# Reordering of the per-chunk step schedule (PHASE, LAST, TAIL) and moving the output step Y one phase earlier

A Trainium2 kernel in raw Bass, reviewed for correctness before it was run.

## The reference

~~~python
import numpy as np
import jax
import jax.numpy as jnp
def _softmax(x, axis=-1):
    return jax.nn.softmax(x, axis=axis)
def _gelu(x):
    return jax.nn.gelu(x, approximate=True)
def _silu(x):
    return jax.nn.silu(x)
def _sigmoid(x):
    return jax.nn.sigmoid(x)
def _layernorm(x, axis=-1, eps=1e-05):
    m = jnp.mean(x, axis=axis, keepdims=True)
    v = jnp.var(x, axis=axis, keepdims=True)
    return (x - m) / jnp.sqrt(v + eps)
def _scatter_add(tgt, idx, src, axis=0):
    return tgt.at[idx].add(src)
def _segment_sum(src, seg, n):
    return jax.ops.segment_sum(src, seg, n)
kernel_name = 'mk_dlrm_tower_d1_rec_r8_4ed4d6'
def setup_inputs(seed: int=0):
    np.random.seed(seed)
    _w = jnp.asarray
    def _rec_inputs():
        import jax
        import jax.numpy as jnp
        _tk = jax.random.key(seed)
        ids = jnp.stack([jax.random.randint(jax.random.fold_in(_tk, 200 + f), (2048,), 0, v, jnp.int32) for f, v in enumerate([12500, 1000, 1250, 1000, 1000, 1000, 1000, 12500, 12500, 125000, 1000, 1250, 1000, 12500, 1000, 1250, 1000, 1000, 12500, 12500, 1000, 12500, 12500, 1000, 1250, 1000])], axis=1)
        tbl_0 = 0.05 * jax.random.normal(jax.random.fold_in(_tk, 500 + 0), (12500, 128), jnp.float32)
        tbl_1 = 0.05 * jax.random.normal(jax.random.fold_in(_tk, 500 + 1), (1000, 128), jnp.float32)
        tbl_2 = 0.05 * jax.random.normal(jax.random.fold_in(_tk, 500 + 2), (1250, 128), jnp.float32)
        tbl_3 = 0.05 * jax.random.normal(jax.random.fold_in(_tk, 500 + 3), (1000, 128), jnp.float32)
        tbl_4 = 0.05 * jax.random.normal(jax.random.fold_in(_tk, 500 + 4), (1000, 128), jnp.float32)
        tbl_5 = 0.05 * jax.random.normal(jax.random.fold_in(_tk, 500 + 5), (1000, 128), jnp.float32)
        tbl_6 = 0.05 * jax.random.normal(jax.random.fold_in(_tk, 500 + 6), (1000, 128), jnp.float32)
        tbl_7 = 0.05 * jax.random.normal(jax.random.fold_in(_tk, 500 + 7), (12500, 128), jnp.float32)
        tbl_8 = 0.05 * jax.random.normal(jax.random.fold_in(_tk, 500 + 8), (12500, 128), jnp.float32)
        tbl_9 = 0.05 * jax.random.normal(jax.random.fold_in(_tk, 500 + 9), (125000, 128), jnp.float32)
        tbl_10 = 0.05 * jax.random.normal(jax.random.fold_in(_tk, 500 + 10), (1000, 128), jnp.float32)
        tbl_11 = 0.05 * jax.random.normal(jax.random.fold_in(_tk, 500 + 11), (1250, 128), jnp.float32)
        tbl_12 = 0.05 * jax.random.normal(jax.random.fold_in(_tk, 500 + 12), (1000, 128), jnp.float32)
        tbl_13 = 0.05 * jax.random.normal(jax.random.fold_in(_tk, 500 + 13), (12500, 128), jnp.float32)
        tbl_14 = 0.05 * jax.random.normal(jax.random.fold_in(_tk, 500 + 14), (1000, 128), jnp.float32)
        tbl_15 = 0.05 * jax.random.normal(jax.random.fold_in(_tk, 500 + 15), (1250, 128), jnp.float32)
        tbl_16 = 0.05 * jax.random.normal(jax.random.fold_in(_tk, 500 + 16), (1000, 128), jnp.float32)
        tbl_17 = 0.05 * jax.random.normal(jax.random.fold_in(_tk, 500 + 17), (1000, 128), jnp.float32)
        tbl_18 = 0.05 * jax.random.normal(jax.random.fold_in(_tk, 500 + 18), (12500, 128), jnp.float32)
        tbl_19 = 0.05 * jax.random.normal(jax.random.fold_in(_tk, 500 + 19), (12500, 128), jnp.float32)
        tbl_20 = 0.05 * jax.random.normal(jax.random.fold_in(_tk, 500 + 20), (1000, 128), jnp.float32)
        tbl_21 = 0.05 * jax.random.normal(jax.random.fold_in(_tk, 500 + 21), (12500, 128), jnp.float32)
        tbl_22 = 0.05 * jax.random.normal(jax.random.fold_in(_tk, 500 + 22), (12500, 128), jnp.float32)
        tbl_23 = 0.05 * jax.random.normal(jax.random.fold_in(_tk, 500 + 23), (1000, 128), jnp.float32)
        tbl_24 = 0.05 * jax.random.normal(jax.random.fold_in(_tk, 500 + 24), (1250, 128), jnp.float32)
        tbl_25 = 0.05 * jax.random.normal(jax.random.fold_in(_tk, 500 + 25), (1000, 128), jnp.float32)
        _rk = jax.random.fold_in(_tk, 7)
        r_dense_features = -0.000520686 + 1.00062 * jax.random.normal(jax.random.fold_in(_rk, 101), (2048, 128), jnp.float32)
        W_top1 = 0.0405887 * jax.random.normal(jax.random.fold_in(_tk, 801), (607, 512), jnp.float32)
        W_top2 = 0.0441942 * jax.random.normal(jax.random.fold_in(_tk, 802), (512, 256), jnp.float32)
        W_top3 = 0.0625 * jax.random.normal(jax.random.fold_in(_tk, 803), (256, 1), jnp.float32)
        b_top1 = jnp.zeros((512,), jnp.float32)
        b_top2 = jnp.zeros((256,), jnp.float32)
        return (r_dense_features, ids, tbl_0, tbl_1, tbl_2, tbl_3, tbl_4, tbl_5, tbl_6, tbl_7, tbl_8, tbl_9, tbl_10, tbl_11, tbl_12, tbl_13, tbl_14, tbl_15, tbl_16, tbl_17, tbl_18, tbl_19, tbl_20, tbl_21, tbl_22, tbl_23, tbl_24, tbl_25, W_top1, b_top1, W_top2, b_top2, W_top3)
    r_dense_features, ids, tbl_0, tbl_1, tbl_2, tbl_3, tbl_4, tbl_5, tbl_6, tbl_7, tbl_8, tbl_9, tbl_10, tbl_11, tbl_12, tbl_13, tbl_14, tbl_15, tbl_16, tbl_17, tbl_18, tbl_19, tbl_20, tbl_21, tbl_22, tbl_23, tbl_24, tbl_25, W_top1, b_top1, W_top2, b_top2, W_top3 = _rec_inputs()
    def _L0_rec_setup():
        import jax, jax.numpy as jnp
        import numpy as np
        B, F, D = (2048, 26, 128)
        key = jax.random.key(seed)
        k1, k2 = jax.random.split(key)
        dense_features = jax.random.normal(k1, (B, D), dtype=jnp.float32)
        sparse_values = jax.random.normal(k2, (B, F, D), dtype=jnp.float32)
        return {'dense_features': dense_features, 'sparse_values': sparse_values}
    _L0_rec_all = _L0_rec_setup()
    _L0_rec_in = {k: v for k, v in _L0_rec_all.items() if k in ()}
    del _L0_rec_all
    return {'r_dense_features': r_dense_features, 'ids': ids, 'tbl_0': tbl_0, 'tbl_1': tbl_1, 'tbl_2': tbl_2, 'tbl_3': tbl_3, 'tbl_4': tbl_4, 'tbl_5': tbl_5, 'tbl_6': tbl_6, 'tbl_7': tbl_7, 'tbl_8': tbl_8, 'tbl_9': tbl_9, 'tbl_10': tbl_10, 'tbl_11': tbl_11, 'tbl_12': tbl_12, 'tbl_13': tbl_13, 'tbl_14': tbl_14, 'tbl_15': tbl_15, 'tbl_16': tbl_16, 'tbl_17': tbl_17, 'tbl_18': tbl_18, 'tbl_19': tbl_19, 'tbl_20': tbl_20, 'tbl_21': tbl_21, 'tbl_22': tbl_22, 'tbl_23': tbl_23, 'tbl_24': tbl_24, 'tbl_25': tbl_25, 'W_top1': W_top1, 'b_top1': b_top1, 'W_top2': W_top2, 'b_top2': b_top2, 'W_top3': W_top3}
def reference(r_dense_features, ids, tbl_0, tbl_1, tbl_2, tbl_3, tbl_4, tbl_5, tbl_6, tbl_7, tbl_8, tbl_9, tbl_10, tbl_11, tbl_12, tbl_13, tbl_14, tbl_15, tbl_16, tbl_17, tbl_18, tbl_19, tbl_20, tbl_21, tbl_22, tbl_23, tbl_24, tbl_25, W_top1, b_top1, W_top2, b_top2, W_top3):
    import jax
    import jax.numpy as jnp
    def _L0_rec_ref(dense_features, sparse_values):
        import jax, jax.numpy as jnp
        import numpy as np
        B, F, D = (2048, 26, 128)
        sd = jnp.einsum('bfd,bd->bf', sparse_values, dense_features)
        ss = jnp.einsum('bfd,bgd->bfg', sparse_values, sparse_values)
        iu, ju = jnp.triu_indices(F, k=1)
        pairs = ss[:, iu, ju]
        return jnp.concatenate([dense_features, sd, pairs], axis=1)
    e = jnp.stack([tbl_0[ids[:, 0]], tbl_1[ids[:, 1]], tbl_2[ids[:, 2]], tbl_3[ids[:, 3]], tbl_4[ids[:, 4]], tbl_5[ids[:, 5]], tbl_6[ids[:, 6]], tbl_7[ids[:, 7]], tbl_8[ids[:, 8]], tbl_9[ids[:, 9]], tbl_10[ids[:, 10]], tbl_11[ids[:, 11]], tbl_12[ids[:, 12]], tbl_13[ids[:, 13]], tbl_14[ids[:, 14]], tbl_15[ids[:, 15]], tbl_16[ids[:, 16]], tbl_17[ids[:, 17]], tbl_18[ids[:, 18]], tbl_19[ids[:, 19]], tbl_20[ids[:, 20]], tbl_21[ids[:, 21]], tbl_22[ids[:, 22]], tbl_23[ids[:, 23]], tbl_24[ids[:, 24]], tbl_25[ids[:, 25]]], axis=1)
    z = _L0_rec_ref(r_dense_features, e)
    z = z.reshape(z.shape[0], -1)
    h = jnp.concatenate([z, r_dense_features], axis=1)
    h = jnp.maximum(h @ W_top1 + b_top1, 0.0)
    h = jnp.maximum(h @ W_top2 + b_top2, 0.0)
    y = h @ W_top3
    return y
_drawn_inputs = setup_inputs
def setup_inputs(seed=0):
    import zlib
    import numpy as np
    out = dict(_drawn_inputs(seed))
    spreads = {'b_top1': (0.0, 0.1), 'b_top2': (0.0, 0.1)}
    factors = {}
    for name, (base, spread) in spreads.items():
        noise = np.random.default_rng([zlib.crc32(name.encode()), seed]).standard_normal(out[name].shape)
        drawn = base * np.exp(spread * noise) if base else spread * noise
        out[name] = jnp.asarray(drawn.astype(out[name].dtype))
    for name, factor in factors.items():
        out[name] = (out[name] * factor).astype(out[name].dtype)
    return out
~~~

## The kernel before

This version passed the check below.

~~~python
from contextlib import ExitStack
from itertools import accumulate
import concourse.bass as bass
from concourse import mybir
B, F, D = 2048, 26, 128
H1, H2 = 512, 256
NPAIR = F * (F - 1) // 2
ONE_HOT = (1, 3, 4, 5, 6, 10, 12, 14, 16, 17)
ROWS = 1000
GATHERED = tuple(f for f in range(F) if f not in ONE_HOT)
NO, NG = len(ONE_HOT), len(GATHERED)
COLUMNS = GATHERED + ONE_HOT
CH = 256
NCH = B // CH
TILES = CH // 128
GROUPS = CH // 4
FW = F + 1
KT = 8
KP = ROWS // KT
SPLIT = KP // 16 * 16
TILE_W = 128 * FW
ET_TILES = 3
PHASE = (
    "T0 O5 Y0 G4 G5 O6 G6 G7 T1 O7 D0 D1 D2 O8 T2 X0 D3 D4 D5 D6 D7 D8 O9 T3 Z0 K0 O0 T4 G0 G1 O1 G2 G3 Z1 T5 O2 K1 "
    "T6 Z2 O3 K2 T7 O4 M0").split()
LAST = (
    "T0 O5 Y0 G4 G5 O6 G6 G7 T1 O7 D0 D1 D2 O8 T2 X0 D3 D4 D5 D6 D7 D8 O9 T3 Z0 K0 T4 G0 G1 G2 G3 Z1 T5 K1 "
    "Z2 K2 T6 M0 y0 T7").split()
TAIL = (
    "G4 G5 G6 G7 D0 D1 D2 D3 D4 D5 D6 D7 D8 X0 Z0 K0 Z1 K1 Z2 K2 M0 y0").split()
AHEAD = 5
MOVES = ("SSSS",) * 9
LAST_MOVES = ("SSAA", "SSAP", "SSAA", "SSAP", "SSAA", "SSAP", "SSAA", "SSAP", "SSAA")
G_STEPS = 8
def later(kind, n):
    if kind == "O" and n < AHEAD:
        return 1
    if kind in "Y":
        return -2
    return -1 if kind in "DZXKMYy" or kind == "G" and n >= G_STEPS // 2 else 0
PLAN = [(step[0].upper(), p + later(step[0], int(step[1:])), int(step[1:])) for p in range(-1, NCH + 1)
        for step in (PHASE if p < NCH - 1 else LAST if p < NCH else TAIL)
        if 0 <= p + later(step[0], int(step[1:])) < NCH]
SIZES = (4, 4, 4, 4)
FIELD_AT = list(accumulate(SIZES, initial=0))
TR_TABLES = max(SIZES)
TR_HALF = len(SIZES)
TR_SLOTS = TILES * TR_HALF
PAIRS = (NO + 1) // 2
G_BANKS = 4
G_GROUPS = GROUPS // G_BANKS
ID_RING = 2
OH_RING = 12
ROW_RING = 6
STAGES = 5
def ends_pair(n):
    return n % 2 == 1 or n == NO - 1
STARTED = [x for x in PLAN if x[0] == "T" or x[0] == "O" and x[2] % 2 == 0]
SLOT = {x: i for i, x in enumerate(STARTED)}
EMPTIED = {(kind, c, n - n % 2 if kind == "O" else n): i for i, (kind, c, n) in enumerate(
    x for x in PLAN if x[0] == "T" or x[0] == "O" and ends_pair(x[2]))}
BLOCKS = ((6, 4, 0, 0), (14, 4, 0, 80), (10, 4, 1, 0), (0, 2, 1, 64), (22, 2, 1, 116), (24, 2, 1, 124),
          (2, 2, 2, 0), (4, 2, 2, 48), (18, 4, 2, 92))
KZ = 3
ZW = KZ * 128
W_READY = 1 + 2 * (KZ + 2)
BIAS_ROW = ZW - 1
QUARTERS = 4
ET_BANKS = 4
LANDED = [16 * QUARTERS * sum(block[2] == part for block in BLOCKS) for part in range(KZ)]
def z_inputs():
    rows = [-1] * ZW
    for i0, n, part, at in BLOCKS:
        for j in range(i0 + 1, FW):
            for i in range(i0, i0 + n):
                r = part * 128 + at + (j - i0 - 1) * n + i - i0
                if j == F:
                    rows[r] = D + COLUMNS[i]
                elif j > i:
                    a, b = sorted((COLUMNS[i], COLUMNS[j]))
                    rows[r] = D + F + a * (F - 1) - a * (a - 1) // 2 + b - a - 1
    return rows
def rows_use(c, n):
    i = c * TR_SLOTS + n
    landed = sum(16 * SIZES[j % TR_HALF] for j in range(i % ROW_RING, i + 1, ROW_RING))
    return i % ROW_RING, landed
def wait(eng, sem, value):
    if value > 0:
        eng.wait_ge(sem, value)
def dlrm_tower(nc, dense_t, ids_gather, ids_one_hot, tables, w1_dense, w1_z, w2, b2, w3, out):
    f32, f32r, i32 = mybir.dt.float32, mybir.dt.float32r, mybir.dt.int32
    ALU, ACT = mybir.AluOpType, mybir.ActivationFunctionType
    ctx = ExitStack()
    with ctx:
        def sb(name, shape, dt=f32):
            return ctx.enter_context(nc.sbuf_tensor(name, shape, dt))
        def banks(name, n):
            return [ctx.enter_context(nc.psum_tensor(f"{name}{i}", [128, 512], f32)) for i in range(n)]
        def sem(name):
            return ctx.enter_context(nc.semaphore(name))
        ident = sb("ident", [128, 128])
        first_row = sb("first_row", [128, 1])
        table_hi = sb("table_hi", [128, NO, KT, D], f32r)
        table_lo = sb("table_lo", [128, NO, KT, D], f32r)
        idx = sb("idx", [128, NCH * TILES * NG], i32)
        rows = sb("rows", [128, ROW_RING, TR_TABLES, D])
        idb = sb("idb", [128, ID_RING, 2, CH], i32)
        one_hot = sb("one_hot", [128, OH_RING, CH], f32r)
        xt = [sb(f"xt{i}", [128, CH]) for i in range(2)]
        et = sb("et", [128, ET_TILES * TILE_W])
        gram = sb("gram", [128, GROUPS * F])
        zt_raw = sb("zt_raw", [128, KZ, CH])
        x_parts = [sb(f"x_{part}", [128, CH], f32r) for part in ("hi", "lo")]
        zt_parts = [sb(f"zt_{part}", [128, KZ, CH], f32r) for part in ("hi", "lo")]
        h1_parts = [sb(f"h1_{part}", [128, H1 // 128, CH], f32r) for part in ("hi", "lo")]
        h2 = sb("h2", [128, H2 // 128, CH])
        y = h2[0:1, 0, :]
        spare = et[:, (ET_TILES - 1) * TILE_W:]
        raw = sb("raw", [128, 1024])
        W = KT * D
        staging = [spare[:, i * W:(i + 1) * W] for i in range(3)] + \
            [raw[:, i * W:(i + 1) * W] for i in range(STAGES - 4)] + [gram[:, 0:W]]
        table = [staging[n % STAGES].rearrange("p (k d) -> p k d", k=KT) for n in range(NO)]
        flat_h2, flat_z = [t[:, :, :].rearrange("p a b -> p (a b)") for t in (h2, zt_raw)]
        w1_raw = [flat_h2, flat_z[:, 0:H1], raw[:, 0:H1], spare[:, W:W + H1]]
        w1_again = raw[:, H1:2 * H1]
        w2_raw = spare[:, 0:W]
        w1_parts = [sb(f"w1_{part}", [128, 1 + KZ, H1], f32r) for part in ("hi", "lo")]
        w2_parts = [sb(f"w2_{part}", [128, H1 // 128, H2], f32r) for part in ("hi", "lo")]
        w3s = sb("w3s", [128, H2 // 128])
        b2s = sb("b2s", [128, H2 // 128])
        et_ps = banks("et_ps", ET_BANKS)
        g_ps = banks("g_ps", 2)
        m_ps = banks("m_ps", 2)
        idx_in = [sem(f"idx_in{i}") for i in range(2)]
        idb_in = [sem(f"idb_in{i}") for i in range(ID_RING)]
        table_in = [sem(f"table_in{n}") for n in range(NO)]
        xt_in = [sem(f"xt_in{i}") for i in range(2)]
        w_in = [sem(f"w_in{i}") for i in range(KZ + 3)]
        consts = sem("consts")
        table_hi_done = sem("table_hi_done")
        table_lo_done = sem("table_lo_done")
        w_ready = sem("w_ready")
        one_set = sem("one_set")
        z_in = [sem(f"z_in{n}") for n in range(KZ)]
        z_in_late = [sem(f"z_in_late{n}") for n in range(KZ)]
        g_cleared = sem("g_cleared")
        rows_in = [sem(f"rows_in{j}") for j in range(ROW_RING)]
        oh_ready = sem("oh_ready")
        oh_used = sem("oh_used")
        t_done = sem("t_done")
        et_copied = sem("et_copied")
        xt_copied = sem("xt_copied")
        g_done = sem("g_done")
        g_copied = sem("g_copied")
        zt_hi_done = sem("zt_hi_done")
        zt_split = sem("zt_split")
        x_hi_done = sem("x_hi_done")
        x_split = sem("x_split")
        h1_sums = sem("h1_sums")
        h1_hi_done = sem("h1_hi_done")
        h1_split = sem("h1_split")
        h2_sums = sem("h2_sums")
        h2_done = sem("h2_done")
        y_sums = sem("y_sums")
        y_copied = sem("y_copied")
        y_out = sem("y_out")
        waits_apart = sem("waits_apart")
        block = ctx.enter_context(nc.Block())
        def apart(eng):
            eng.sem_inc(waits_apart, 1)
        def et_tile(tile):
            return et[:, tile % ET_TILES * TILE_W:(tile % ET_TILES + 1) * TILE_W]
        def et_fields(tile, f, n):
            return et_tile(tile).rearrange("d (b f) -> d f b", f=FW)[:, f:f + n, :]
        def move_block(eng, c, n, quarters, landed=z_in):
            i0, width, part, at = BLOCKS[n]
            for q in quarters:
                src = gram[32 * q + i0 + 1:32 * q + FW, i0 * GROUPS:(i0 + width) * GROUPS]
                dst = zt_raw[at:at + width * (F - i0), part, q * GROUPS:(q + 1) * GROUPS]
                eng.dma_start(dst, src.rearrange("j (i g) -> j i g", i=width)).then_inc(landed[part], 16)
        def quarters_of(engine, c, n):
            return [q for q in range(QUARTERS) if (MOVES if c < NCH - 1 else LAST_MOVES)[n][q] == engine]
        def landed_late(part):
            return sum(16 * len(quarters_of("P", NCH - 1, n)) for n, block in enumerate(BLOCKS) if block[2] == part)
        def await_gram(eng, c):
            eng.wait_ge(g_copied, (c + 1) * G_BANKS)
            eng.wait_ge(one_set, 1)
            wait(eng, zt_split, c * KZ)
        @block.sync
        def _(sp):
            def load_ids(pair):
                c, i = divmod(pair, PAIRS)
                before, half = divmod(pair - ID_RING, PAIRS)
                wait(sp, oh_ready, (before * NO + min(2 * half + 2, NO)) * KT)
                n = min(2, NO - 2 * i)
                src = ids_one_hot[c:c + 1, 2 * i:2 * i + n, :]
                sp.dma_start(idb[:, pair % ID_RING, 0:n, :], src.broadcast_to([128, n, CH]))\
                    .then_inc(idb_in[pair % ID_RING], 16)
            def load_dense(c):
                wait(sp, xt_copied, c - 1)
                wait(sp, x_split, c - 1)
                sp.dma_start(xt[c % 2][:, :], dense_t[:, c * CH:(c + 1) * CH]).then_inc(xt_in[c % 2], 16)
            first = TILES * NG
            sp.dma_start(idx[:, 0:first], ids_gather[:, 0:first]).then_inc(idx_in[0], 16)
            load_ids(0)
            for n, f in enumerate(ONE_HOT):
                if n >= STAGES:
                    sp.wait_ge(table_lo_done, n - STAGES + 1)
                src = tables[f].rearrange("(p k) d -> p k d", k=KT)
                sp.dma_start(table[n][0:SPLIT], src[0:SPLIT]).then_inc(table_in[n], 16)
                sp.dma_start(table[n][SPLIT:KP], src[SPLIT:KP]).then_inc(table_in[n], 16)
                if n == 1:
                    load_ids(1)
                if n == 4:
                    load_dense(0)
                if n in (5, 7, NO - 1):
                    load_ids({5: 2, 7: 3}.get(n, PAIRS - 1))
            loaded = PAIRS
            sp.dma_start(idx[:, first:], ids_gather[:, first:]).then_inc(idx_in[1], 16)
            load_dense(1)
            sp.wait_ge(table_lo_done, 9)
            sp.dma_start(w1_raw[0], w1_dense[0:D, :]).then_inc(w_in[0], 16)
            sp.dma_start(w1_again, w1_dense[D:, :]).then_inc(w_in[0], 16)
            for k in range(KZ):
                sp.dma_start(w1_raw[1 + k], w1_z[k * 128:(k + 1) * 128, :]).then_inc(w_in[1 + k], 16)
            sp.dma_start(w2_raw.rearrange("p (k n) -> p k n", n=H2), w2.rearrange("(k p) n -> p k n", p=128))\
                .then_inc(w_in[KZ + 1], 16)
            sp.dma_start(b2s[:, :], b2).then_inc(w_in[KZ + 2], 16)
            sp.dma_start(w3s[:, :], w3).then_inc(w_in[KZ + 2], 16)
            for kind, c, n in PLAN:
                if kind == "O" and ends_pair(n):
                    pair = c * PAIRS + n // 2 + ID_RING
                    if loaded <= pair < NCH * PAIRS:
                        load_ids(pair)
                        if pair % PAIRS == 0 and pair // PAIRS >= 2:
                            load_dense(pair // PAIRS)
                if kind == "D":
                    if n == 0:
                        await_gram(sp, c)
                    move_block(sp, c, n, quarters_of("S", c, n))
        @block.gpsimd
        def _(pool):
            nc.gpsimd.memset(ident[:, :], 0.0).then_inc(consts, 1)
            nc.gpsimd.iota(first_row[:, :], [[0, 1]], base=0, channel_multiplier=KT,
                           allow_small_or_imprecise_dtypes=True).then_inc(consts, 1)
            pool.wait_ge(consts, 2)
            nc.gpsimd.affine_select(out=ident[:, :], in_=ident[:, :], compare_op=ALU.not_equal, fill=1.0,
                                    base=0, pattern=[[-1, 128]], channel_multiplier=1).then_inc(consts, 1)
            pool.wait_ge(idx_in[0], 16)
            for i in range(NCH * TR_SLOTS):
                if i == TR_SLOTS:
                    pool.wait_ge(idx_in[1], 16)
                wait(pool, t_done, i - ROW_RING + 1)
                apart(pool)
                tile, j = divmod(i, TR_HALF)
                for n in range(SIZES[j]):
                    k = FIELD_AT[j] + n
                    nc.gpsimd.indirect_dma_start(
                        out=rows[:, i % ROW_RING, n, :], out_offset=None, in_=tables[GATHERED[k]],
                        in_offset=bass.IndirectOffsetOnAxis(idx[:, tile * NG + k:tile * NG + k + 1], 0))\
                        .then_inc(rows_in[i % ROW_RING], 16)
            await_gram(pool, NCH - 1)
            for n in range(len(BLOCKS)):
                move_block(pool, NCH - 1, n, quarters_of("P", NCH - 1, n), z_in_late)
        @block.scalar
        def _(act):
            def table_hi_part(n):
                act.wait_ge(table_in[n], 32)
                nc.scalar.copy(table_hi[0:KP, n], table[n][0:KP]).then_inc(table_hi_done, 1)
            for n in range(STAGES):
                table_hi_part(n)
            for kind, c, n in PLAN:
                if kind == "O" and n == 0:
                    wait(act, g_done, (c - 1) * G_BANKS + G_BANKS // 2)
                    if c == 1:
                        act.wait_ge(table_lo_done, NO)
                        act.wait_ge(w_ready, W_READY)
                    act.wait_ge(xt_in[c % 2], (c // 2 + 1) * 16)
                    for t in range(TILES):
                        last = nc.scalar.copy(et_fields(TILES * c + t, F, 1)[:, 0, :].rearrange("d (q g) -> d q g", q=4),
                                              xt[c % 2][:, :].rearrange("d (q t g) -> d t q g", q=4, t=TILES)[:, t])
                    last.then_inc(xt_copied, 1)
                if kind == "O" and ends_pair(n):
                    act.wait_ge(oh_used, (c * NO + n + 1) * KT)
                    held = n % 2 + 1
                    src = et_ps[SLOT["O", c, n - n % 2] % ET_BANKS][:, 0:held * CH]\
                        .rearrange("d (f t b) -> d t f b", f=held, t=TILES)
                    for t in range(TILES):
                        last = nc.scalar.copy(et_fields(TILES * c + t, NG + n - n % 2, held), src[:, t])
                    last.then_inc(et_copied, 1)
                if kind == "O" and c == 0 and n + STAGES < NO:
                    table_hi_part(n + STAGES)
                if kind == "T":
                    act.wait_ge(t_done, c * TR_SLOTS + n + 1)
                    tile, j = divmod(c * TR_SLOTS + n, TR_HALF)
                    src = et_ps[SLOT["T", c, n] % ET_BANKS][:, 0:SIZES[j] * 128]
                    nc.scalar.copy(et_fields(tile, FIELD_AT[j], SIZES[j]),
                                   src.rearrange("d (f b) -> d f b", f=SIZES[j])).then_inc(et_copied, 1)
                if kind == "G" and n % 2 == 1:
                    bank = n // 2
                    act.wait_ge(g_done, c * G_BANKS + bank + 1)
                    if c == 0 and n == 1:
                        act.wait_ge(table_lo_done, NO)
                    if c > 0 and n == 1:
                        for part in range(KZ):
                            act.wait_ge(z_in[part], c * LANDED[part])
                    dst = gram[:, :].rearrange("p (f g) -> p g f", f=F)[:, bank * G_GROUPS:(bank + 1) * G_GROUPS, :]
                    src = g_ps[bank % 2][:, 0:G_GROUPS * F].rearrange("p (g f) -> p g f", f=F)
                    nc.scalar.copy(dst, src).then_inc(g_copied, 1)
                if kind == "D":
                    if n == 0:
                        await_gram(act, c)
                    move_block(act, c, n, quarters_of("A", c, n))
                if kind == "Z":
                    late = landed_late(n) if c == NCH - 1 else 0
                    wait(act, z_in_late[n], late)
                    act.wait_ge(z_in[n], (c + 1) * LANDED[n] - late)
                    if c == 0:
                        act.wait_ge(w_ready, W_READY)
                    wait(act, h1_sums, 2 * c)
                    nc.scalar.copy(zt_parts[0][:, n, :], zt_raw[:, n, :]).then_inc(zt_hi_done, 1)
                if kind == "K" and n == KZ - 1:
                    if c == 0:
                        act.wait_ge(w_ready, W_READY)
                        act.wait_ge(w_in[KZ + 2], 32)
                    wait(act, h2_sums, c)
                    for half in range(2):
                        act.wait_ge(h1_sums, 2 * c + half + 1)
                        nc.scalar.activation(h1_parts[0][:, 2 * half:2 * half + 2, :],
                                             m_ps[half][:, :].rearrange("p (m b) -> p m b", m=2), ACT.Relu)\
                            .then_inc(h1_hi_done, 1)
                if kind == "M":
                    act.wait_ge(h2_sums, c + 1)
                    wait(act, y_out, c * 16)
                    for m in range(2):
                        last = nc.scalar.activation(h2[:, m, :], m_ps[0][:, m * CH:(m + 1) * CH], ACT.Relu,
                                                    bias=b2s[:, m:m + 1])
                    last.then_inc(h2_done, 1)
                if kind == "Y":
                    act.wait_ge(y_sums, c + 1)
                    nc.scalar.copy(y, m_ps[1][0:1, 0:CH]).then_inc(y_copied, 1)
                    act.wait_ge(y_copied, c + 1)
                    act.dma_start(out[:, c * CH:(c + 1) * CH], y).then_inc(y_out, 16)
            act.wait_ge(y_out, NCH * 16)
        @block.vector
        def _(dve):
            for bank in g_ps:
                nc.vector.memset(bank[:, 0:G_GROUPS * F], 0.0).then_inc(g_cleared, 1)
            def split_parts(parts, src, hi_done, count, done):
                hi, lo = parts
                nc.vector.tensor_copy(hi, src).then_inc(hi_done, 1)
                dve.wait_ge(hi_done, count)
                nc.vector.tensor_tensor(lo, src, hi.bitcast(f32), ALU.subtract).then_inc(done, 1)
            def table_lo_part(n):
                dve.wait_ge(table_hi_done, n + 1)
                nc.vector.tensor_tensor(table_lo[0:KP, n], table[n][0:KP], table_hi[0:KP, n].bitcast(f32),
                                        ALU.subtract).then_inc(table_lo_done, 1)
            def build(unit):
                c, n = divmod(unit, NO)
                pair = c * PAIRS + n // 2
                if n % 2 == 0:
                    dve.wait_ge(idb_in[pair % ID_RING], (pair // ID_RING + 1) * 16)
                for k in range(KT):
                    at = unit * KT + k
                    wait(dve, oh_used, at - OH_RING + 1)
                    nc.vector.tensor_scalar(one_hot[0:KP, at % OH_RING, :], idb[0:KP, pair % ID_RING, n % 2, :],
                                            first_row[0:KP, 0:1], float(k), ALU.subtract, ALU.is_equal)\
                        .then_inc(oh_ready, 1)
                if unit + 1 < NO:
                    table_lo_part(unit + 1)
            def split_weights(k):
                if k == 0:
                    dve.wait_ge(w_in[0], 32)
                    nc.vector.tensor_tensor(w1_raw[0], w1_raw[0], w1_again, ALU.add).then_inc(w_ready, 1)
                    dve.wait_ge(w_ready, 1)
                else:
                    dve.wait_ge(w_in[k], 16)
                if k <= KZ:
                    split_parts([t[:, k, :] for t in w1_parts], w1_raw[k], w_ready, 2 * k + 2, w_ready)
                else:
                    split_parts([t[:, :, :] for t in w2_parts], w2_raw.rearrange("p (k n) -> p k n", n=H2),
                                w_ready, 2 * k + 2, w_ready)
            nc.vector.memset(zt_raw[96:128, KZ - 1, :], 1.0).then_inc(one_set, 1)
            dve.wait_ge(consts, 3)
            table_lo_part(0)
            build(0)
            for kind, c, n in PLAN:
                if kind == "O" and c * NO + n + 1 < NCH * NO:
                    build(c * NO + n + 1)
                if kind == "G" and c == 0 and n < 4:
                    for k in ((0, 1), (2,), (3,), (4,))[n]:
                        split_weights(k)
                if kind == "G" and n == 7:
                    wait(dve, h1_sums, 2 * c)
                    dve.wait_ge(xt_in[c % 2], (c // 2 + 1) * 16)
                    split_parts([t[:, :] for t in x_parts], xt[c % 2][:, :], x_hi_done, c + 1, x_split)
                if kind == "Z":
                    dve.wait_ge(zt_hi_done, c * KZ + n + 1)
                    nc.vector.tensor_tensor(zt_parts[1][:, n, :], zt_raw[:, n, :], zt_parts[0][:, n, :].bitcast(f32),
                                            ALU.subtract).then_inc(zt_split, 1)
                if kind == "K" and n == KZ - 1:
                    for half in range(2):
                        dve.wait_ge(h1_hi_done, 2 * c + half + 1)
                        hi, lo = [t[:, 2 * half:2 * half + 2, :] for t in h1_parts]
                        nc.vector.scalar_tensor_tensor(lo, m_ps[half][:, :].rearrange("p (m b) -> p m b", m=2), 0.0,
                                                       hi.bitcast(f32), ALU.max, ALU.subtract).then_inc(h1_split, 1)
        @block.tensor
        def _(pe):
            pe.wait_ge(consts, 3)
            def first_layer(c, k):
                for m in range(4):
                    for a, b in ((0, 0), (1, 0), (0, 1)):
                        rhs = zt_parts[b][:, k - 1, :] if k else x_parts[b][:, :]
                        last = nc.tensor.matmul(m_ps[m // 2][:, m % 2 * CH:(m % 2 + 1) * CH],
                                                w1_parts[a][:, k, m * 128:(m + 1) * 128], rhs,
                                                start=k == m % 2 == 0 and (a, b) == (0, 0),
                                                stop=k == KZ and m % 2 == 1 and (a, b) == (0, 1))
                    if k == KZ and m % 2 == 1:
                        last.then_inc(h1_sums, 1)
            for kind, c, n in PLAN:
                if (kind == "T" or kind == "O" and n % 2 == 0) and SLOT[kind, c, n] >= ET_BANKS:
                    pe.wait_ge(et_copied, EMPTIED[STARTED[SLOT[kind, c, n] - ET_BANKS]] + 1)
                if kind == "T":
                    place, landed = rows_use(c, n)
                    ps = et_ps[SLOT["T", c, n] % ET_BANKS]
                    pe.wait_ge(rows_in[place], landed)
                    for k in range(SIZES[n % TR_HALF]):
                        last = nc.tensor.transpose(ps[:, k * 128:(k + 1) * 128], rows[:, place, k, :], ident[:, :])
                    last.then_inc(t_done, 1)
                if kind == "O":
                    ps = et_ps[SLOT["O", c, n - n % 2] % ET_BANKS]
                    for k in range(KT):
                        at = (c * NO + n) * KT + k
                        pe.wait_ge(oh_ready, at + 1)
                        for part in (table_hi, table_lo):
                            last = nc.tensor.matmul(ps[:, n % 2 * CH:(n % 2 + 1) * CH], part[0:KP, n, k, :],
                                                    one_hot[0:KP, at % OH_RING, :], start=k == 0 and part is table_hi,
                                                    stop=k == KT - 1 and part is table_lo)
                        last.then_inc(oh_used, 1)
                if kind == "G":
                    bank = n // 2
                    if c == 0 and n == 0:
                        pe.wait_ge(g_cleared, 2)
                    if n % (G_STEPS // 2) == 0:
                        slot = (n // (G_STEPS // 2) + 1) * TR_HALF - 1
                        pe.wait_ge(et_copied, max(EMPTIED["T", c, slot], EMPTIED["O", c, (NO - 1) // 2 * 2]) + 1)
                        pe.wait_ge(xt_copied, c + 1)
                    if n % 2 == 0:
                        wait(pe, g_copied, c * G_BANKS + bank - 1)
                    e = et_tile(TILES * c + n // (G_STEPS // 2))
                    for i in range(GROUPS // G_STEPS):
                        grp = n * GROUPS // G_STEPS + i
                        for q in range(4):
                            at, col = (32 * q + grp % 32) * FW, grp % G_GROUPS * F
                            last = nc.tensor.matmul(g_ps[bank % 2][32 * q:32 * q + FW, col:col + F], e[:, at:at + FW],
                                                    e[:, at:at + F], start=True, stop=True)
                    if n % 2 == 1:
                        last.then_inc(g_done, 1)
                if kind == "X":
                    if c == 0:
                        pe.wait_ge(w_ready, W_READY)
                    pe.wait_ge(x_split, c + 1)
                    wait(pe, h1_split, 2 * c)
                    wait(pe, y_copied, c)
                    first_layer(c, 0)
                if kind == "K":
                    pe.wait_ge(zt_split, c * KZ + n + 1)
                    first_layer(c, n + 1)
                if kind == "M":
                    for m in range(2):
                        for k in range(4):
                            if m == 0 and k == 0:
                                pe.wait_ge(h1_split, 2 * c + 1)
                            if m == 0 and k == 2:
                                pe.wait_ge(h1_split, 2 * c + 2)
                            for a, b in ((0, 0), (1, 0), (0, 1)):
                                last = nc.tensor.matmul(m_ps[0][:, m * CH:(m + 1) * CH],
                                                        w2_parts[a][:, k, m * 128:(m + 1) * 128],
                                                        h1_parts[b][:, k, :],
                                                        start=k == 0 and (a, b) == (0, 0),
                                                        stop=k == 3 and (a, b) == (0, 1))
                    last.then_inc(h2_sums, 1)
                if kind == "Y":
                    pe.wait_ge(h2_done, c + 1)
                    for k in range(H2 // 128):
                        last = nc.tensor.matmul(m_ps[1][0:1, 0:CH], w3s[:, k:k + 1], h2[:, k, :],
                                                start=k == 0, stop=k == H2 // 128 - 1)
                    last.then_inc(y_sums, 1)
def kernel(**inputs):
    import numpy as np
    import concourse.bacc as bacc
    from concourse.bass_utils import run_bass_kernel_spmd
    nc = bacc.Bacc("TRN2", target_bir_lowering=False, num_devices=1)
    arrays = {}
    def give(name, a):
        a = np.ascontiguousarray(a)
        arrays[name] = a
        return nc.dram_tensor(name, a.shape, mybir.dt.from_np(a.dtype), kind="ExternalInput").ap()
    ids = np.asarray(inputs["ids"])
    gather = ids[:, list(GATHERED)].reshape(NCH, QUARTERS, TILES, 32, NG).transpose(1, 3, 0, 2, 4)\
        .reshape(128, NCH * TILES * NG)
    one_hot = ids[:, list(ONE_HOT)].reshape(NCH, QUARTERS, TILES, 32, NO).transpose(0, 4, 2, 1, 3).reshape(NCH, NO, CH)
    w1 = np.asarray(inputs["W_top1"])
    z_rows = np.array(z_inputs())
    w1_z = np.zeros((ZW, H1), w1.dtype)
    w1_z[z_rows >= 0] = w1[z_rows[z_rows >= 0]]
    w1_z[BIAS_ROW] = np.asarray(inputs["b_top1"])
    args = [
        give("dense_t", np.asarray(inputs["r_dense_features"]).T),
        give("ids_gather", gather),
        give("ids_one_hot", one_hot),
        [give(f"tbl_{f}_in", np.asarray(inputs[f"tbl_{f}"])) for f in range(F)],
        give("w1_dense", np.concatenate([w1[:D], w1[D + F + NPAIR:]])),
        give("w1_z", w1_z),
        give("w2", np.asarray(inputs["W_top2"])),
        give("b2", np.asarray(inputs["b_top2"]).reshape(H2 // 128, 128).T),
        give("w3", np.asarray(inputs["W_top3"]).reshape(H2 // 128, 128).T),
    ]
    out = nc.dram_tensor("out", (1, B), mybir.dt.float32, kind="ExternalOutput").ap()
    dlrm_tower(nc, *args, out)
    r = run_bass_kernel_spmd(nc, [arrays], core_ids=[0])
    return r.results[0]["out"].reshape(B, 1)
~~~

## The change

The change reorders the steps that every engine but GpSimd walks through PLAN. The second-half Gram matmuls come near the start of a phase, and the moves, first-layer and second-layer steps of the previous chunk are spread between gathers and one-hot lookups. The output step Y now runs in the same phase as M of its chunk, so the separate `y0` spelling and the shift of -2 are dropped. The aim is a denser TensorE stream with shorter waits between layers.

~~~diff
--- before.py
+++ after.py
@@ -20,23 +20,23 @@
 SPLIT = KP // 16 * 16
 TILE_W = 128 * FW
 ET_TILES = 3
 PHASE = (
-    "T0 O5 Y0 G4 G5 O6 G6 G7 T1 O7 D0 D1 D2 O8 T2 X0 D3 D4 D5 D6 D7 D8 O9 T3 Z0 K0 O0 T4 G0 G1 O1 G2 G3 Z1 T5 O2 K1 "
-    "T6 Z2 O3 K2 T7 O4 M0").split()
+    "O5 G4 G5 G6 G7 T0 D0 D1 O6 D2 D3 X0 O7 D4 T1 D5 O8 D6 Z0 D7 K0 D8 T2 O9 O0 Z1 T3 K1 O1 G0 G1 Z2 T4 "
+    "K2 O2 G2 G3 T5 O3 M0 T6 O4 Y0 T7").split()
 LAST = (
-    "T0 O5 Y0 G4 G5 O6 G6 G7 T1 O7 D0 D1 D2 O8 T2 X0 D3 D4 D5 D6 D7 D8 O9 T3 Z0 K0 T4 G0 G1 G2 G3 Z1 T5 K1 "
-    "Z2 K2 T6 M0 y0 T7").split()
+    "O5 G4 G5 G6 G7 T0 D0 D1 O6 D2 D3 X0 O7 D4 T1 D5 O8 D6 Z0 D7 K0 D8 T2 O9 Z1 T3 K1 G0 G1 Z2 T4 K2 G2 "
+    "G3 T5 M0 T6 Y0 T7").split()
 TAIL = (
-    "G4 G5 G6 G7 D0 D1 D2 D3 D4 D5 D6 D7 D8 X0 Z0 K0 Z1 K1 Z2 K2 M0 y0").split()
+    "G4 G5 G6 G7 D0 D1 D2 D3 D4 D5 D6 D7 D8 X0 Z0 K0 Z1 K1 Z2 K2 M0 Y0").split()
 AHEAD = 5
 MOVES = ("SSSS",) * 9
 LAST_MOVES = ("SSAA", "SSAP", "SSAA", "SSAP", "SSAA", "SSAP", "SSAA", "SSAP", "SSAA")
 G_STEPS = 8
 def later(kind, n):
     if kind == "O" and n < AHEAD:
         return 1
-    if kind in "Y":
+    if kind in "":
         return -2
     return -1 if kind in "DZXKMYy" or kind == "G" and n >= G_STEPS // 2 else 0
 PLAN = [(step[0].upper(), p + later(step[0], int(step[1:])), int(step[1:])) for p in range(-1, NCH + 1)
         for step in (PHASE if p < NCH - 1 else LAST if p < NCH else TAIL)
~~~

## The check

The check is the build for the chip, then a run in the instruction-level simulator with its race detector on. The run must end, and the outputs must be finite and agree with the reference within bounds. The ways it can end:

A. it passes
B. a data race: two accesses to the same memory (SBUF, PSUM or DRAM) that nothing orders, a PSUM bank conflict among them
C. a semaphore race: a wait that different increments can meet, or an increment or clear that is not ordered with a wait and can change what the wait sees
D. deadlock or hang: instructions wait on each other for ever, whether the build finds the cycle, the simulator stops, or the run times out
E. NaN or inf turns up in an output or on the way
F. wrong values: finite, but they differ from the reference by more than the check allows
G. a read of memory that was never written or still holds another tile's data, or an access out of bounds
H. the build refuses the kernel: no space, an operand or instruction that the hardware rules do not allow, or a check of the builder such as low-precision accumulation
I. the chip stops the program with an error

## The review, before the run

**Shape of the schedule.** Each engine but GpSimd walks PLAN in order. In phase p, T, O5–O9 and G0–G3 belong to chunk p, and O0–O4 to chunk p+1. G4–G7, D, X, Z, K, M and now Y belong to chunk p-1. `kind in ""` is false for every real kind, so Y falls through to -1. Only the order changed; no wait in an engine body did.

**`et` tiles: the place that deserves the least trust.** There are three tile slots, and chunk c writes tiles 2c and 2c+1. Tile 2c+1 takes the slot of tile 2(c-1), which G0–G3 of chunk c-1 read. ScalarE protects this at O0 with `wait(act, g_done, (c - 1) * G_BANKS + G_BANKS // 2)`. At O0 of chunk 1 the value is 2. TensorE raises `g_done` only at odd G steps, so ScalarE stops there until G3 of chunk 0.

On TensorE, G0 of chunk 0 has `slot` = 3 and waits `et_copied` for `max(EMPTIED["T", c, slot], EMPTIED["O", c, (NO - 1) // 2 * 2]) + 1`. It therefore needs ScalarE's copy for T3 of chunk 0.

- The old PHASE had `O9 T3 Z0 K0 O0 T4 G0 G1 O1 G2 G3`. ScalarE copied T3 before it stopped at O0, and TensorE could reach G3 without further help from it.
- The new PHASE has `T2 O9 O0 Z1 T3 K1 O1 G0 G1 Z2 T4 K2 O2 G2 G3`. O0 of chunk 1 now precedes T3 of chunk 0.

Counting emptied banks in the new plan: O1=0, O3=1, O5=2, T0=3, O7=4, T1=5, T2=6, O9=7, T3=8. TensorE at G0 needs `et_copied` >= 9. ScalarE has issued eight increments when it reaches O0 of chunk 1, where it needs `g_done` >= 2 while the value is 0. The ninth copy sits behind that wait. Neither engine can move.

**Can another engine break the cycle?** No.
- `g_done` is raised only by TensorE and `et_copied` only by ScalarE.
- VectorE passes G0 and G1, then enters `build(13)` at O2 of chunk 1. At k=4 it needs `oh_used` >= 97, while TensorE has given 96.
- `w_ready` therefore also stays short of 11, which ScalarE would need next at the same O0.
- SyncE and GpSimd end up waiting on `g_copied` or `oh_ready`, and on `t_done`.

**Does TensorE really reach G0?** Yes. O0 of chunk 1 has slot 8 and needs slot 4 (O6, emptied at O7). T3 has slot 9 and needs slot 5 (T1). Both copies come before ScalarE's stop. O1 of chunk 1 continues an open bank, and VectorE has built its one-hot rows.

**Checked and found safe.**
- `et_ps` ring: at most one T starts between the two halves of any O pair, so no slot waits on a pair that closes later. Increments and `EMPTIED` indices follow the same PLAN order.
- Table staging in `spare`, `raw` and `gram`: nothing before O0 of chunk 1 changes which staging area is used, and the `table_lo_done` waits are intact.
- Y one phase earlier: TensorE waits `h2_done` c+1, and the preceding M waited `h1_split` 2c+2, so `m_ps[1]` is free. The next X waits `y_copied`, and the next M waits `y_out`.
- Gram banks: G2 needs `g_copied` >= 4c and G4 needs 4c+1, both raised earlier in the plan.
- `zt_raw`: the moves wait `zt_split` c*KZ, and Z waits the landed counts. Order within each part of a chunk is still D, Z, K, and M comes after them.
- LAST and TAIL contain no O0, so they add no cycle of this kind.
- Shapes, layouts, dtypes and split-precision arithmetic are untouched, and no new uninitialised read appears before the stop.

The stop comes in phase 0, before any output is written and before the reordered middle and last layers run.

Chances: A 2%, B 2%, C 1%, D 93%, E 0%, F 1%, G 0.5%, H 0.5%, I 0%.

Forecast: D

## The result

The version deadlocked.

~~~text
DeadlockException: Deadlock detected!
simulate(): machine quiescent with 13 timeline(s) still parked — deadlock:
  core 0 I-105: parked on SemWait { wait: SyncWait { sync_type: semaphore, id: 140, ant_name: Some("oh_ready"), wait_mode: sem_ge_imm, wait_value: Some(112), wait_reg: None }, receive_overhead_ns: 0 }
  core 0 I-1434: parked on SemWait { wait: SyncWait { sync_type: semaphore, id: 145, ant_name: Some("g_done"), wait_mode: sem_ge_imm, wait_value: Some(2), wait_reg: None }, receive_overhead_ns: 4 }
  core 0 I-2244: parked on SemWait { wait: SyncWait { sync_type: semaphore, id: 141, ant_name: Some("oh_used"), wait_mode: sem_ge_imm, wait_value: Some(97), wait_reg: None }, receive_overhead_ns: 7 }
  core 0 I-2246: parked on DeviceAcquire { device: Engine { engine: DVE, component: WAIT_STAGE }, role: OTHER, parts: DeviceParts { mask: 65535, mode: 0 } }
  core 0 I-2248: parked on DeviceAcquire { device: Engine { engine: DVE, component: WAIT_STAGE }, role: OTHER, parts: DeviceParts { mask: 65535, mode: 0 } }
  core 0 I-2250: parked on DeviceAcquire { device: Engine { engine: DVE, component: WAIT_STAGE }, role: OTHER, parts: DeviceParts { mask: 65535, mode: 0 } }
  core 0 I-2252: parked on DeviceAcquire { device: Engine { engine: DVE, component: WAIT_STAGE }, role: OTHER, parts: DeviceParts { mask: 65535, mode: 0 } }
  core 0 I-2254: parked on DeviceAcquire { device: Engine { engine: DVE, component: WAIT_STAGE }, role: OTHER, parts: DeviceParts { mask: 65535, mode: 0 } }
  core 0 I-2256: parked on DeviceAcquire { device: Engine { engine: DVE, component: WAIT_STAGE }, role: OTHER, parts: DeviceParts { mask: 65535, mode: 0 } }
  core 0 I-2258: parked on DeviceAcquire { device: Engine { engine: DVE, component: WAIT_STAGE }, role: OTHER, parts: DeviceParts { mask: 65535, mode: 0 } }
  core 0 I-2260: parked on DeviceAcquire { device: Engine { engine: DVE, component: WAIT_STAGE }, role: OTHER, parts: DeviceParts { mask: 65535, mode: 0 } }
  core 0 I-3786: parked on SemWait { wait: SyncWait { sync_type: semaphore, id: 143, ant_name: Some("et_copied"), wait_mode: sem_ge_imm, wait_value: Some(9), wait_reg: None }, receive_overhead_ns: 12 }
  core 0 I-624: parked on SemWait { wait: SyncWait { sync_type: semaphore, id: 142, ant_name: Some("t_done"), wait_mode: sem_ge_imm, wait_value: Some(5), wait_reg: None }, receive_overhead_ns: 8 }
  Core 0: PE waits for ACT, ACT waits for PE.
[cut]
~~~

## The repair

A later version passed the same check. Against the failing version:

~~~diff
--- before.py
+++ after.py
@@ -21,15 +21,15 @@
 TILE_W = 128 * FW
 ET_TILES = 3
 PHASE = (
-    "O5 G4 G5 G6 G7 T0 D0 D1 O6 D2 D3 X0 O7 D4 T1 D5 O8 D6 Z0 D7 K0 D8 T2 O9 O0 Z1 T3 K1 O1 G0 G1 Z2 T4 "
-    "K2 O2 G2 G3 T5 O3 M0 T6 O4 Y0 T7").split()
+    "O5 G4 G5 G6 G7 T0 O6 D0 D1 D2 D3 X0 O7 T1 D4 D5 D6 O8 Z0 D7 D8 K0 T2 O9 Z1 T3 K1 Z2 G0 G1 O0 G2 G3 "
+    "K2 T4 O1 T5 M0 O2 Y0 O3 T6 O4 T7").split()
 LAST = (
-    "O5 G4 G5 G6 G7 T0 D0 D1 O6 D2 D3 X0 O7 D4 T1 D5 O8 D6 Z0 D7 K0 D8 T2 O9 Z1 T3 K1 G0 G1 Z2 T4 K2 G2 "
-    "G3 T5 M0 T6 Y0 T7").split()
+    "O5 G4 G5 G6 G7 T0 O6 D0 D1 D2 D3 X0 O7 T1 D4 D5 D6 O8 Z0 D7 D8 K0 T2 O9 Z1 T3 K1 Z2 G0 G1 G2 G3 K2 "
+    "T4 M0 T5 Y0 T6 T7").split()
 TAIL = (
     "G4 G5 G6 G7 D0 D1 D2 D3 D4 D5 D6 D7 D8 X0 Z0 K0 Z1 K1 Z2 K2 M0 Y0").split()
 AHEAD = 5
-MOVES = ("SSSS",) * 9
+MOVES = ("SSAA",) * 9
 LAST_MOVES = ("SSAA", "SSAP", "SSAA", "SSAP", "SSAA", "SSAP", "SSAA", "SSAP", "SSAA")
 G_STEPS = 8
 def later(kind, n):
@@ -53,6 +53,7 @@
 OH_RING = 12
 ROW_RING = 6
 STAGES = 5
+GRAMS = 1
 def ends_pair(n):
     return n % 2 == 1 or n == NO - 1
 STARTED = [x for x in PLAN if x[0] == "T" or x[0] == "O" and x[2] % 2 == 0]
@@ -108,7 +109,7 @@
         one_hot = sb("one_hot", [128, OH_RING, CH], f32r)
         xt = [sb(f"xt{i}", [128, CH]) for i in range(2)]
         et = sb("et", [128, ET_TILES * TILE_W])
-        gram = sb("gram", [128, GROUPS * F])
+        gram = [sb(f"gram{i}", [128, GROUPS * F]) for i in range(GRAMS)]
         zt_raw = sb("zt_raw", [128, KZ, CH])
         x_parts = [sb(f"x_{part}", [128, CH], f32r) for part in ("hi", "lo")]
         zt_parts = [sb(f"zt_{part}", [128, KZ, CH], f32r) for part in ("hi", "lo")]
@@ -117,9 +118,9 @@
         y = h2[0:1, 0, :]
         spare = et[:, (ET_TILES - 1) * TILE_W:]
         raw = sb("raw", [128, 1024])
+        late = gram[GRAMS - 1]
         W = KT * D
-        staging = [spare[:, i * W:(i + 1) * W] for i in range(3)] + \
-            [raw[:, i * W:(i + 1) * W] for i in range(STAGES - 4)] + [gram[:, 0:W]]
+        staging = [spare[:, i * W:(i + 1) * W] for i in range(3)] + [raw[:, 0:W], gram[0][:, 0:W]]
         table = [staging[n % STAGES].rearrange("p (k d) -> p k d", k=KT) for n in range(NO)]
         flat_h2, flat_z = [t[:, :, :].rearrange("p a b -> p (a b)") for t in (h2, zt_raw)]
         w1_raw = [flat_h2, flat_z[:, 0:H1], raw[:, 0:H1], spare[:, W:W + H1]]
@@ -176,7 +177,7 @@
         def move_block(eng, c, n, quarters, landed=z_in):
             i0, width, part, at = BLOCKS[n]
             for q in quarters:
-                src = gram[32 * q + i0 + 1:32 * q + FW, i0 * GROUPS:(i0 + width) * GROUPS]
+                src = gram[c % GRAMS][32 * q + i0 + 1:32 * q + FW, i0 * GROUPS:(i0 + width) * GROUPS]
                 dst = zt_raw[at:at + width * (F - i0), part, q * GROUPS:(q + 1) * GROUPS]
                 eng.dma_start(dst, src.rearrange("j (i g) -> j i g", i=width)).then_inc(landed[part], 16)
         def quarters_of(engine, c, n):
@@ -300,12 +301,12 @@
                 if kind == "G" and n % 2 == 1:
                     bank = n // 2
                     act.wait_ge(g_done, c * G_BANKS + bank + 1)
-                    if c == 0 and n == 1:
+                    if c < GRAMS and n == 1:
                         act.wait_ge(table_lo_done, NO)
-                    if c > 0 and n == 1:
+                    if c >= GRAMS and n == 1:
                         for part in range(KZ):
-                            act.wait_ge(z_in[part], c * LANDED[part])
-                    dst = gram[:, :].rearrange("p (f g) -> p g f", f=F)[:, bank * G_GROUPS:(bank + 1) * G_GROUPS, :]
+                            act.wait_ge(z_in[part], (c - GRAMS + 1) * LANDED[part])
+                    dst = gram[c % GRAMS][:, :].rearrange("p (f g) -> p g f", f=F)[:, bank * G_GROUPS:(bank + 1) * G_GROUPS, :]
                     src = g_ps[bank % 2][:, 0:G_GROUPS * F].rearrange("p (g f) -> p g f", f=F)
                     nc.scalar.copy(dst, src).then_inc(g_copied, 1)
                 if kind == "D":
~~~

## Which parts matter

Each of these was run through the same check:

- only the part of the repair at lines 24 to 28 (from `"O5 G4 G5 G6 G7 T0 D0 D1 O6 D2 D3 X0 O7 D4 T1 D5 O8 D6 Z0 D7 K0 D8 T2 `) of the failing version: passed the check
- only the part of the repair at lines 32 to 32 (from `MOVES = ("SSSS",) * 9`) of the failing version: deadlocked, as before
- only the part of the repair at lines 56 to 56 (from `def ends_pair(n):`) of the failing version: deadlocked, as before

## Why

The fault is the place of `O0` in the new `PHASE`: `T2 O9 O0 Z1 T3 K1 O1 G0 G1 Z2 T4 K2 O2 G2 G3`. Every engine but GpSimd walks `PLAN` in order. In phase 0, `O0` belongs to chunk 1, while `T3` and `G0` to `G3` belong to chunk 0.

**ScalarE.** At `O0` of chunk 1 it runs `wait(act, g_done, (c - 1) * G_BANKS + G_BANKS // 2)`, which is `g_done` >= 2. TensorE raises `g_done` only under `if n % 2 == 1`, so the second increment comes with G3 of chunk 0. ScalarE's copy for T3 of chunk 0 stands after this wait.

**TensorE.** At G0 of chunk 0, which stands before G3, it waits for `max(EMPTIED["T", c, slot], EMPTIED["O", c, (NO - 1) // 2 * 2]) + 1`, with `slot` = 3. The banks emptied in plan order are O1=0, O3=1, O5=2, T0=3, O7=4, T1=5, T2=6, O9=7, T3=8, so the wait is `et_copied` >= 9.

ScalarE has issued eight of these increments, and the ninth is the T3 copy behind its own wait. TensorE therefore waits for ScalarE's T3, and ScalarE waits for TensorE's G3. The tool reports both values, `g_done` 2 and `et_copied` 9, and says "PE waits for ACT, ACT waits for PE."

The other parked waits follow from this:
- VectorE at O2 of chunk 1 builds unit 13. At k=4, `at` is 108 and it needs `oh_used` >= 97. TensorE has finished 12 units of eight, which is 96. Eight later VectorE instructions are parked on `WAIT_STAGE`.
- `oh_ready` therefore stands at 108, and SyncE at O3 of chunk 1 needs 112.
- TensorE has done T0 to T3, so GpSimd, at i=10, waits for `t_done` 5.

The old `PHASE` had `O9 T3 Z0 K0 O0 T4 G0 G1 O1 G2 G3`. There ScalarE emptied T3 before it stopped at `O0`, and TensorE could reach G3.

**The repair.** The run of lines 24 to 28 alone passed, so the new schedule strings remove the fault. They have `O9 Z1 T3 K1 Z2 G0 G1 O0 G2 G3`. T3 now stands before `O0` on ScalarE, so `et_copied` can reach 9 and TensorE can enter G0.

From G1 to G3, TensorE needs nothing that ScalarE does after its stop. O0 of chunk 1 has slot 9 and needs the bank of slot 5 (T1), which is already copied. G2's wait on `g_copied` has the value 0.

VectorE's `build(11)` at O0 needs at most `oh_used` >= 84, which TensorE's O0 supplies. VectorE then passes G2 and G3 and brings `w_ready` to 11, which ScalarE also needs at `O0`.

This cures the cycle and silences nothing: every wait is kept. The `g_done` wait has to stay, because chunk 1's second tile, tile 3, takes the `et` slot of tile 0, which G0 to G3 of chunk 0 read.

The new `MOVES` alone deadlocked as before, and so did `GRAMS = 1` alone. The `gram` list and its indexing were not needed, since lines 24 to 28 passed without them. Moving Y to shift -1 is not the cause: the passing run keeps `kind in ""`.

**Not settled.** `PHASE` and `LAST` were not run apart. By the code only `PHASE` matters here, since `LAST` contains no `O0`. By the same reading, moving only `T3` ahead of `O0` in the failing `PHASE` would break this cycle in phase 0, but a second one would remain in phase 1 (not run). There ScalarE at `O0` of chunk 2 waits for `g_done` >= 6, which comes with G3 of chunk 1. Before that G3, TensorE meets K1 of chunk 0, which waits for VectorE's Z1, and that waits for ScalarE's Z1, which still stands after `O0`. The repaired `PHASE` has Z1 and Z2 as well as T3 before `O0`.

## On a chip

The same hang would be expected on a chip, ending in a timeout: the two waits are semaphore waits in the program itself, and no timing can satisfy them. This rests on the code and on the Trainium skill's page "Debugging Trainium Hangs", which names an unsatisfiable set of semaphore waits as a cause of kernel hangs; no chip run is shown.

## The review in hindsight

The review was right. The deciding step was to take the one `g_done` wait at `O0`, ask which TensorE step raises the second increment, and then list the emptied banks in the new order: "TensorE at G0 needs `et_copied` >= 9. ScalarE has issued eight increments when it reaches O0 of chunk 1". The 9, and the `g_done` >= 2 that ScalarE waits for, appear in the tool's message.

It also closed the side doors. It checked that TensorE really reaches G0 (slots 8 and 9), and it gave VectorE's stop as `oh_used` >= 97 against 96; the message confirms the 97.

One small looseness remains: "SyncE and GpSimd end up waiting on `g_copied` or `oh_ready`, and on `t_done`." SyncE's wait could have been fixed by counting. Chunk 0's first `D` comes only in phase 1, after O3 of chunk 1, where pair 8 needs `oh_ready` >= 112 while VectorE stops at 108. So it is `oh_ready`, as reported. This does not touch the forecast.

## What to carry to other kernels

When one plan string orders the steps of several in-order engines, a reorder that leaves every wait unchanged can still deadlock. For each wait that guards a reused buffer, find the step that raises its last needed increment, then check, in every phase, that no step leading up to it needs, directly or through another engine, work which the waiting engine does after its wait. Here the ring guard on `g_done` at `O0` moved ahead of the copy of `T3`, and counting the emptied banks in plan order (eight against nine) shows the cycle without a run.
